# A change to a kernel

A Trainium2 kernel in Tile for eight cores. Each change is traced through the code before it is run; then its result is given, and at the end why.

## The inputs

From the reference program:

~~~python
kernel_name = 'mk_sandwich_d1_jaxref_r8_e9f66d'
~~~

The reference program's inputs, by name, type and shape, before any split over the cores:

~~~text
L0_attn_x: bfloat16 [1, 2048, 256]
L0_attn_wq_codes: bfloat16 [256, 2048]
L0_attn_wq_scales: bfloat16 [8, 2048]
L0_attn_bq: bfloat16 [2048]
L0_attn_wk_codes: bfloat16 [256, 2048]
L0_attn_wk_scales: bfloat16 [8, 2048]
L0_attn_bk: bfloat16 [2048]
L0_attn_wv_codes: bfloat16 [256, 2048]
L0_attn_wv_scales: bfloat16 [8, 2048]
L0_attn_bv: bfloat16 [2048]
L0_attn_wo_codes: bfloat16 [2048, 256]
L0_attn_wo_scales: bfloat16 [64, 256]
L0_attn_bo: bfloat16 [256]
L0_ffn_Wr: bfloat16 [256, 8]
L0_ffn_Wg: bfloat16 [8, 256, 176]
L0_ffn_Wu: bfloat16 [8, 256, 176]
L0_ffn_Wd: bfloat16 [8, 176, 256]
~~~

## The kernel

This version passes the check below.

~~~python
from contextlib import ExitStack
import numpy as np
import concourse.bass as bass
import concourse.tile as tile
from concourse import mybir
ACT = mybir.ActivationFunctionType
ALU = mybir.AluOpType
F32 = mybir.dt.float32
BF16 = mybir.dt.bfloat16
F16 = mybir.dt.float16
_ALL8 = ("core_a", "core_b", "hbm")
S, D, I, E = 2048, 256, 176, 8
NCH = 4
NT = S // 128
EI = E * I
NB = EI // 128
R_LO, R_HI = 2.0 ** -15, 1.0
GROUPS = [list(range(8))]
SCALE = 1.0 / float(np.sqrt(128.0))
EPS = 1e-5
def input_shard_spec():
    return {
        "L0_attn_wq_codes": (None, _ALL8), "L0_attn_wq_scales": (None, _ALL8), "L0_attn_bq": (_ALL8,),
        "L0_attn_wk_codes": (None, _ALL8), "L0_attn_wk_scales": (None, _ALL8), "L0_attn_bk": (_ALL8,),
        "L0_attn_wv_codes": (None, _ALL8), "L0_attn_wv_scales": (None, _ALL8), "L0_attn_bv": (_ALL8,),
        "L0_attn_wo_codes": (_ALL8, None), "L0_attn_wo_scales": (_ALL8, None),
    }
def kernel(tc: tile.TileContext, ins: dict, outs: list) -> None:
    nc = tc.nc
    out = outs[0][0]
    g = {k[3:]: v for k, v in ins.items()}
    x = g["attn_x"][0]
    with ExitStack() as ctx:
        const = ctx.enter_context(tc.sbuf_pool(name="const", bufs=1))
        work = ctx.enter_context(tc.sbuf_pool(name="work", bufs=2))
        ppool = ctx.enter_context(tc.sbuf_pool(name="ppool", bufs=2))
        pp = ctx.enter_context(tc.sbuf_pool(name="pp", bufs=1))
        small = ctx.enter_context(tc.sbuf_pool(name="small", bufs=4))
        ps_s = ctx.enter_context(tc.psum_pool(name="ps_s", bufs=2))
        ps_o = ctx.enter_context(tc.psum_pool(name="ps_o", bufs=1))
        ps_m = ctx.enter_context(tc.psum_pool(name="ps_m", bufs=2))
        ctx.enter_context(tc.manual_schedule())
        warm = const.tile([128, 512], F16, name="warm")
        nc.vector.memset(warm[:], 0.0)
        mhalf = const.tile([128, 4], F32, name="mhalf")
        nc.gpsimd.memset(mhalf[:], -0.5)
        epst = const.tile([128, 1], F32, name="epst")
        nc.gpsimd.memset(epst[:], EPS)
        tab = const.tile([128, 1], F32, name="tab")
        x_sb = const.tile([128, NT, D], BF16, name="x_sb")
        xv = x.rearrange("(c p j) d -> c p j d", c=NCH, j=4)
        W, bias = {}, {}
        def load_codes(n, dq):
            codes = const.tile([128, 2, 256], BF16, name=f"{n}_codes_sb")
            dq.dma_start(out=codes[:], in_=g[f"attn_{n}_codes"].rearrange("(k p) f -> p k f", p=128))
            W[n] = (const.tile([128, 2, 256], BF16, name=f"{n}_sb"), codes)
        def load_scl(n, dq):
            scl = const.tile([128, 2, 256], BF16, name=f"{n}_scl_sb")
            sc = g[f"attn_{n}_scales"].rearrange("(k b) f -> b k f", b=4)
            for k in range(2):
                dq.dma_start(out=scl[:, k, :], in_=sc[:, k, :].unsqueeze(1).broadcast_to([4, 32, 256]))
            W[n] += (scl,)
        def dequant(n, eng):
            w, codes, scl = W[n]
            eng.tensor_tensor(w[:], codes[:], scl[:], ALU.mult)
            W[n] = w
        def load_b(n, dq):
            t = const.tile([128, 2], BF16, name=f"{n}_raw")
            dq.dma_start(out=t[:], in_=g[f"attn_{n}"].rearrange("(h p) -> p h", p=128))
            bias[n] = (const.tile([128, 2], F32, name=f"{n}_f"), t)
        nc.sync.dma_start(out=x_sb[:, 0:2, :], in_=xv[0][:, 0:2, :])
        nc.sync.dma_start(out=x_sb[:, 2:4, :], in_=xv[0][:, 2:4, :])
        load_codes("wk", nc.sync)
        nc.scalar.activation(tab[:], mhalf[:, 0:1], ACT.Exp)
        load_scl("wk", nc.scalar)
        nc.sync.dma_start(out=x_sb[:, 4:8, :], in_=xv[1])
        load_codes("wq", nc.sync)
        load_scl("wq", nc.scalar)
        load_b("bk", nc.sync)
        load_b("bq", nc.sync)
        load_codes("wv", nc.sync)
        load_scl("wv", nc.sync)
        nc.sync.dma_start(out=x_sb[:, 8:12, :], in_=xv[2])
        nc.sync.dma_start(out=x_sb[:, 12:16, :], in_=xv[3])
        load_codes("wo", nc.sync)
        load_scl("wo", nc.sync)
        load_b("bv", nc.sync)
        bo_sb = const.tile([128, D], BF16, name="bo_sb")
        nc.sync.dma_start(out=bo_sb[:], in_=g["attn_bo"].rearrange("(o d) -> o d", o=1).broadcast_to([128, D]))
        wr = const.tile([128, 2, E], BF16, name="wr")
        nc.sync.dma_start(out=wr[:], in_=g["ffn_Wr"].rearrange("(k p) e -> p k e", p=128))
        sel_np = np.zeros((128, 195), np.float16)
        for p in range(128):
            sel_np[p, 4 * (p % 16) + 67] = 1.0
        sel = const.tile([128, 195], F16, name="sel")
        nc.sync.dma_start(out=sel[:], in_=nc.inline_tensor(sel_np, name="sel_c")[:, :])
        esel_np = np.zeros((E, EI), np.float16)
        for e in range(E):
            esel_np[e, e * I:(e + 1) * I] = 0.5
        esel = const.tile([E, EI], F16, name="esel")
        nc.sync.dma_start(out=esel[:], in_=nc.inline_tensor(esel_np, name="esel_c")[:, :])
        pid = nc.sync.partition_id()
        xr = x.rearrange("(c r m) d -> r c m d", c=NCH, r=8)[bass.ds(pid, 1)][0]
        xo_pair = const.tile([128, D], BF16, name="xo_pair")
        xo_one = [const.tile([64, D], BF16, name=f"xo{c}") for c in (2, 3)]
        for c in range(2):
            nc.sync.dma_start(out=xo_pair[64 * c:64 * c + 64, :], in_=xr[c])
            nc.sync.dma_start(out=xo_one[c][:], in_=xr[2 + c])
        wg = const.tile([128, 2, EI], BF16, name="wg")
        wu = const.tile([128, 2, EI], BF16, name="wu")
        for t, n in ((wg, "ffn_Wg"), (wu, "ffn_Wu")):
            for k in range(2):
                nc.sync.dma_start(out=t[:, k, :].rearrange("p (e i) -> p e i", e=E),
                                  in_=g[n][:, 128 * k:128 * k + 128, :].rearrange("e p i -> p e i"))
        wd = const.tile([128, NB, D], BF16, name="wd")
        nc.sync.dma_start(out=wd[:], in_=g["ffn_Wd"].rearrange("e i d -> (e i) d").rearrange("(b p) d -> p b d", p=128))
        ident = const.tile([128, 128], F16, name="ident")
        nc.gpsimd.memset(ident[:], 0.0)
        nc.gpsimd.affine_select(out=ident[:], in_=ident[:], compare_op=ALU.not_equal, fill=1.0, base=0,
                                pattern=[[-1, 128]], channel_multiplier=1)
        ones = const.tile([128, 128], F16, name="ones")
        nc.gpsimd.memset(ones[:], 1.0)
        ones32 = const.tile([128, 1], F32, name="ones32")
        nc.gpsimd.memset(ones32[:], 1.0)
        okf = const.tile([128, NCH, 2, 8], F32, name="okf")
        def warm_up(k):
            ps = ps_s.tile([128, 512], F32, name="wu", tag="s")
            for i in range(k):
                nc.tensor.matmul(ps[:], lhsT=warm[:, :128], rhs=warm[:], start=True, stop=True)
        xnT = const.tile([128, 2, S], F16, name="xnT")
        qT = const.tile([128, 2, S], F16, name="qT")
        kT = const.tile([128, 2, S], F16, name="kT")
        v = const.tile([128, NT, 2, 129], F16, name="v")
        nc.gpsimd.memset(v[:, :, :, 128:129], 1.0)
        lns = {}
        def ln_stats(q, t0, t1, last=True):
            if q not in lns:
                lns[q] = [small.tile([128, 4, 6], F32, name="st", tag="st"), small.tile([128, 4, 2], F32, name="mv", tag="mv"),
                          small.tile([128, 4], F32, name="rs", tag="rs"), work.tile([128, 4, D], F16, name="xn", tag="xn")]
            st, mv, rs, xn = lns[q]
            for jj in range(t0, t1):
                nc.vector.bn_stats(st[:, jj, :], x_sb[:, 4 * q + jj, :])
            if not last:
                return
            if q:
                t0, t1 = 0, 4
            for jj in range(t0, t1):
                nc.vector.bn_aggr(mv[:, jj, :], st[:, jj, :])
            nc.vector.tensor_scalar(rs[:, t0:t1], mv[:, t0:t1, 1], EPS, None, ALU.add)
            nc.gpsimd.tensor_tensor(rs[:, t0:t1], rs[:, t0:t1], mhalf[:, t0:t1], ALU.pow)
        def ln_apply(q, t0, t1, eng):
            st, mv, rs, xn = lns[q]
            for jj in range(t0, t1):
                eng.tensor_scalar(xn[:, jj, :], x_sb[:, 4 * q + jj, :], mv[:, jj, 0:1], rs[:, jj:jj + 1], ALU.subtract, ALU.mult)
        def transp(q):
            xn = lns[q][3]
            for k in range(2):
                tp = ps_m.tile([128, 512], F16, name="tp", tag="m")
                for jj in range(4):
                    nc.tensor.transpose(tp[:, 128 * jj:128 * jj + 128], xn[:, jj, 128 * k:128 * k + 128], ident[:])
                (nc.vector.tensor_copy if k else nc.scalar.copy)(xnT[:, k, 512 * q:512 * q + 512], tp[:])
        def proj(dst, w, b, h, c, eng="v"):
            ps = ps_m.tile([128, 512], F32, name="pj", tag="m")
            for k in range(2):
                nc.tensor.matmul(ps[:], lhsT=W[w][:, k, 128 * h:128 * h + 128], rhs=xnT[:, k, 512 * c:512 * c + 512], start=k == 0, stop=k == 1)
            d = dst[:, h, 512 * c:512 * c + 512]
            if eng == "v":
                nc.vector.tensor_scalar(d, ps[:], bias[b][:, h:h + 1], None, ALU.add)
            else:
                nc.scalar.activation(d, ps[:], ACT.Identity, bias=bias[b][:, h:h + 1])
        def kproj(h, c, eng="v"):
            proj(kT, "wk", "bk", h, c, eng)
        def qproj(h, c, eng="v"):
            proj(qT, "wq", "bq", h, c, eng)
        def vproj(j2, eng):
            ps = ps_m.tile([128, 2, 256], F32, name="pv", tag="m")
            for jj in range(2):
                for k in range(2):
                    j = 2 * j2 + jj
                    nc.tensor.matmul(ps[:, jj, :], lhsT=xnT[:, k, 128 * j:128 * j + 128], rhs=W["wv"][:, k, :], start=k == 0, stop=k == 1)
            (nc.vector.tensor_copy if eng == "v" else nc.scalar.copy)(v[:, 2 * j2:2 * j2 + 2, :, :128], ps[:].rearrange("p j (h d) -> p j h d", h=2))
        bias_o = const.tile([128, D], F32, name="bias_o")
        bias16 = const.tile([128, 2, D], F16, name="bias16")
        bvr = const.tile([128, 2, 128], BF16, name="bvr")
        def mk_bvr():
            nc.gpsimd.tensor_copy(bias["bv"][0][:], bias["bv"][1][:])
            for h in range(2):
                nc.vector.tensor_scalar(bvr[:, h, :], ones[:], bias["bv"][0][:, h:h + 1], None, ALU.mult)
        def mk_bias_o():
            ps = ps_m.tile([128, 512], F32, name="bo", tag="m")
            for h in range(2):
                nc.tensor.matmul(ps[:, :D], lhsT=bvr[:, h, :], rhs=W["wo"][:, h, :], start=h == 0, stop=h == 1)
            nc.vector.scalar_tensor_tensor(bias_o[:], bo_sb[:], 0.125, ps[:, :D], ALU.mult, ALU.add)
            for i in range(2):
                nc.gpsimd.tensor_copy(bias16[:, i, :], bias_o[:])
        seg = {}
        def open_seg(s_i):
            seg[s_i] = dict(P=ppool.tile([128, NT, 512], F16, name="P", tag="P"))
        def qk(step, nmT=None):
            s_i, gi = divmod(step, 8)
            c, h = divmod(s_i, 2)
            if gi == 0:
                open_seg(s_i)
            P = seg[s_i]["P"]
            s = ps_s.tile([128, 2, 512], F32, name="s", tag="s")
            for i in range(2):
                kb = 2 * gi + i
                nc.tensor.matmul(s[:, i, :], lhsT=kT[:, h, 128 * kb:128 * kb + 128], rhs=qT[:, h, 512 * c:512 * c + 512], start=True, stop=nmT is None)
                if nmT is not None:
                    nc.tensor.matmul(s[:, i, :], lhsT=ones[:2, :], rhs=nmT[:], start=False, stop=True)
            nc.scalar.activation(P[:, 2 * gi:2 * gi + 2, :], s[:], ACT.Exp, scale=SCALE)
        def pv(step):
            s_i, gi = divmod(step, 8)
            c, h = divmod(s_i, 2)
            sg = seg[s_i]
            if gi == 0:
                sg["o"] = [ps_o.tile([128, 2, 129], F32, name=f"o{b}", tag=f"o{b}") for b in range(2)]
            P = sg["P"]
            for b in range(2):
                for i in range(2):
                    kb = 2 * gi + i
                    for t in range(2):
                        q0 = 256 * b + 128 * t
                        nc.tensor.matmul(sg["o"][b][:, t, :], lhsT=P[:, kb, q0:q0 + 128], rhs=v[:, kb, h, :],
                                         start=kb == 0 and t == 0, stop=kb == NT - 1 and t == 1)
        ch = [dict() for _ in range(NCH)]
        def part_tile(c):
            ch[c]["part"] = work.tile([128, 4, D], F16, name="part", tag="part")
        def finish_o(s_i, split=False):
            sg = seg[s_i]
            c, h = divmod(s_i, 2)
            if h == 0:
                ch[c]["r"] = small.tile([128, 2, 4], F32, name="r", tag="r")
            r = ch[c]["r"]
            on = sg["on"] = work.tile([128, 4, 128], F16, name="on", tag="on")
            for b in range(2):
                nc.vector.reciprocal(r[:, h, 2 * b:2 * b + 2], sg["o"][b][:, :, 128])
            for b in range(1 if split else 2):
                nc.vector.tensor_tensor(on[:, 2 * b:2 * b + 2, :], sg["o"][b][:, :, :128],
                                        r[:, h, 2 * b:2 * b + 2].unsqueeze(2).broadcast_to([128, 2, 128]), ALU.mult)
            if split:
                for t in range(2, 4):
                    nc.scalar.activation(on[:, t, :], sg["o"][1][:, t - 2, :128], ACT.Copy, scale=r[:, h, t:t + 1])
        def turn_o(s_i, tail=False):
            sg = seg[s_i]
            oT = sg["oT"] = work.tile([128, 512], F16, name="oT", tag=f"oT{s_i % 2}")
            if not tail:
                tp = ps_m.tile([128, 512], F16, name="tpo", tag="m")
                for t in range(4):
                    nc.tensor.transpose(tp[:, 128 * t:128 * t + 128], sg["on"][:, t, :], ident[:])
                nc.vector.tensor_copy(oT[:], tp[:])
                return
            for b in range(2):
                tp = ps_s.tile([128, 256], F16, name="tpo", tag="s")
                for t in range(2):
                    nc.tensor.transpose(tp[:, 128 * t:128 * t + 128], sg["on"][:, 2 * b + t, :], ident[:])
                (nc.vector.tensor_copy if b == 0 else nc.scalar.copy)(oT[:, 256 * b:256 * b + 256], tp[:])
        def flags(c):
            r = ch[c]["r"]
            nc.gpsimd.tensor_scalar(okf[:, c, 0], r[:].rearrange("p h t -> p (h t)"), R_LO, None, ALU.is_ge)
            nc.gpsimd.tensor_scalar(okf[:, c, 1], r[:].rearrange("p h t -> p (h t)"), R_HI, None, ALU.is_le)
        def share_flags():
            okl = const.tile([128, 1], F32, name="okl")
            nc.vector.tensor_reduce(out=okl[:], in_=okf[:].rearrange("p c k t -> p (c k t)"), op=ALU.add, axis=mybir.AxisListType.X)
            oka = const.tile([128, 8, 1], F32, name="oka")
            with tc.collective(replica_groups=GROUPS, shared_outs=[oka[:]], sems=1) as cc:
                (rsem,) = cc.sems
                inc = cc.remote_dma_broadcast_einops(oka[:], okl[:], remote_sem=rsem, repeat="R p f -> S p R f")
                cc.wait_inc(rsem, inc, acquire=[oka[:]])
            return oka
        def count_flags(oka):
            okp = ps_m.tile([128, 512], F32, name="okp", tag="m")
            nc.tensor.matmul(okp[:1, :8], lhsT=ones32[:], rhs=oka[:, :, 0], start=True, stop=True)
            oks = const.tile([1, 1], mybir.dt.int32, name="oks")
            with nc.allow_low_precision("counts are small integers"):
                nc.vector.tensor_reduce(out=oks[:], in_=okp[:1, :8], op=ALU.add, axis=mybir.AxisListType.X)
            return oks
        def outproj(c, t2):
            ps = ps_m.tile([128, 2, 256], F32, name="op", tag="m")
            for i in range(2):
                t = 2 * t2 + i
                for h in range(2):
                    nc.tensor.matmul(ps[:, i, :], lhsT=seg[2 * c + h]["oT"][:, 128 * t:128 * t + 128], rhs=W["wo"][:, h, :], start=h == 0, stop=h == 1)
            nc.vector.tensor_tensor(ch[c]["part"][:, 2 * t2:2 * t2 + 2, :], ps[:],
                                    bias_o[:].unsqueeze(1).broadcast_to([128, 2, 256]), ALU.add)
        def outproj_tail(c, h):
            for t2 in range(2):
                if h == 0:
                    ch[c]["ps", t2] = ps_m.tile([128, 2, 256], F32, name="op", tag="m")
                ps = ch[c]["ps", t2]
                if h == 0:
                    nc.tensor.matmul(ps[:], lhsT=ident[:], rhs=bias16[:], start=True, stop=False)
                for i in range(2):
                    t = 2 * t2 + i
                    nc.tensor.matmul(ps[:, i, :], lhsT=seg[2 * c + h]["oT"][:, 128 * t:128 * t + 128], rhs=W["wo"][:, h, :],
                                     start=False, stop=h == 1 and i == 1)
                if h == 1:
                    (nc.scalar.copy if t2 else nc.vector.tensor_copy)(ch[c]["part"][:, 2 * t2:2 * t2 + 2, :], ps[:])
        def a2a(c):
            part = ch[c]["part"]
            recv = ch[c]["recv"] = work.tile([128, 4, D], F16, name="recv", tag="recv")
            with tc.collective(replica_groups=GROUPS, shared_outs=[recv[:]], sems=1) as cc:
                (rsem,) = cc.sems
                inc = cc.remote_dma_broadcast_einops(
                    recv[:].rearrange("p j d -> p (j d)"), part[:].rearrange("p j d -> p (j d)"),
                    remote_sem=rsem, rearrange="R (S p) f -> S (R p) f")
                cc.wait_inc(rsem, inc, acquire=[recv[:]])
        own = {}
        def own_stats(cs):
            n = 64 * len(cs)
            x_own = xo_pair if len(cs) == 2 else xo_one[cs[0] - 2]
            st = small.tile([n, 6], F32, name="sto", tag=f"sto{n}")
            mv = const.tile([n, 2], F32, name=f"mvo{cs[0]}")
            vxe = const.tile([n, 1], F32, name=f"vxe{cs[0]}")
            xc = const.tile([n, D], F32, name=f"xc{cs[0]}")
            nc.vector.bn_stats(st[:], x_own[:])
            nc.vector.bn_aggr(mv[:], st[:])
            nc.vector.tensor_scalar(vxe[:], mv[:, 1:2], EPS, None, ALU.add)
            nc.vector.tensor_scalar(xc[:], x_own[:], mv[:, 0:1], None, ALU.subtract)
            own[cs[0]] = (vxe, xc, mv)
        def post(cs, tail=False):
            n = 64 * len(cs)
            x_own = xo_pair if len(cs) == 2 else xo_one[cs[0] - 2]
            pa = ps_m.tile([128, 512], F32, name="pa", tag="m")
            for i, c in enumerate(cs):
                for jj in range(4):
                    o0 = 67 - jj - 64 * i
                    nc.tensor.matmul(pa[:n, :D], lhsT=sel[:, o0:o0 + n], rhs=ch[c]["recv"][:, jj, :],
                                     start=jj == 0 and i == 0, stop=jj == 3 and i == len(cs) - 1)
            def stats(src):
                st = small.tile([n, 6], F32, name="st2", tag=f"st2{n}")
                mv = small.tile([n, 2], F32, name="mv2", tag=f"mv2{n}")
                rs = small.tile([n, 1], F32, name="rs2", tag=f"rs2{n}")
                nc.vector.bn_stats(st[:], src)
                nc.vector.bn_aggr(mv[:], st[:])
                if tail:
                    nc.scalar.activation(rs[:], mv[:, 1:2], ACT.Abs_reciprocal_sqrt, bias=epst[:n, :])
                else:
                    nc.vector.tensor_scalar(rs[:], mv[:, 1:2], EPS, None, ALU.add)
                    nc.gpsimd.tensor_tensor(rs[:], rs[:], mhalf[:n, :1], ALU.pow)
                return mv, rs
            vxe, xc, mvo = own[cs[0]]
            mv, rs = stats(pa[:n, :D])
            cov2 = small.tile([n, 1], F32, name="cov2", tag=f"cov2{n}")
            rs2 = small.tile([n, 1], F32, name="rs3", tag=f"rs3{n}")
            x1c = pp.tile([n, D], F32, name="x1c", tag=f"x1c{n}")
            ac = pp.tile([n, D], F32, name="ac", tag=f"ac{n}")
            if tail:
                vm = small.tile([n, 1], F32, name="vm", tag=f"vm{n}")
                mrs = small.tile([n, 1], F32, name="mrs", tag=f"mrs{n}")
                nc.vector.scalar_tensor_tensor(ac[:], pa[:n, :D], 2.0 / D, xc[:], ALU.mult, ALU.mult, accum_out=cov2[:])
                nc.vector.scalar_tensor_tensor(vm[:], mv[:, 1:2], rs[:], cov2[:], ALU.mult, ALU.add)
                nc.scalar.activation(rs2[:], vm[:], ACT.Abs_reciprocal_sqrt, bias=vxe[:], scale=rs[:])
                nc.scalar.activation(tab[:], mhalf[:, 0:1], ACT.Silu)
                nc.vector.scalar_tensor_tensor(x1c[:], pa[:n, :D], rs[:], xc[:], ALU.mult, ALU.add)
                nc.vector.tensor_scalar(mrs[:], mv[:, 0:1], rs[:], None, ALU.mult)
                yield
                yield
                yield
                yield
                yield
            else:
                nc.vector.tensor_scalar(ac[:], pa[:n, :D], mv[:, 0:1], None, ALU.subtract)
                nc.vector.scalar_tensor_tensor(x1c[:], ac[:], 2.0 / D, xc[:], ALU.mult, ALU.mult, accum_out=cov2[:])
                yield
                yield
                yield
                nc.vector.scalar_tensor_tensor(rs2[:], mv[:, 1:2], rs[:], cov2[:], ALU.mult, ALU.add)
                nc.vector.scalar_tensor_tensor(rs2[:], rs2[:], rs[:], vxe[:], ALU.mult, ALU.add)
                nc.gpsimd.tensor_tensor(rs2[:], rs2[:], mhalf[:n, :1], ALU.pow)
                nc.vector.scalar_tensor_tensor(x1c[:], ac[:], rs[:], xc[:], ALU.mult, ALU.add)
                yield
                yield
            xn2 = pp.tile([n, D], F16, name="xn2", tag=f"xn2{n}")
            if tail:
                nc.vector.tensor_scalar(xn2[:], x1c[:], mrs[:], rs2[:], ALU.subtract, ALU.mult)
            else:
                nc.vector.tensor_scalar(xn2[:], x1c[:], rs2[:], None, ALU.mult)
            yield
            tp = ps_m.tile([128, 2, n], F16, name="tp2", tag="m")
            for k in range(2):
                nc.tensor.transpose(tp[:, k, :], xn2[:, 128 * k:128 * k + 128], ident[:n, :n])
            ob = pp.tile([n, D], BF16, name="ob", tag=f"ob{n}")
            xT = pp.tile([128, 2, n], F16, name="xT", tag=f"xT{n}")
            nc.vector.tensor_copy(xT[:], tp[:])
            x1 = pp.tile([n, D], F32, name="x1", tag=f"x1{n}")
            if not tail:
                nc.vector.scalar_tensor_tensor(x1[:], ac[:], rs[:], x_own[:], ALU.mult, ALU.add)
            yield
            yield
            pr = ps_m.tile([128, 512], F32, name="pr", tag="m")
            for k in range(2):
                nc.tensor.matmul(pr[:n, :E], lhsT=xT[:, k, :], rhs=wr[:, k, :], start=k == 0, stop=k == 1)
            lg = small.tile([n, E], F32, name="lg", tag=f"lg{n}")
            nc.vector.tensor_copy(lg[:], pr[:n, :E])
            m8 = small.tile([n, 8], F32, name="m8", tag=f"m8{n}")
            nc.vector.max(m8[:], lg[:])
            nm = small.tile([n, 1], F32, name="nm", tag=f"nm{n}")
            nc.vector.tensor_scalar(nm[:], m8[:, 0:1], m8[:, 1:2], -0.5, ALU.add, ALU.mult)
            ex = small.tile([n, E], F32, name="ex", tag=f"ex{n}")
            nc.scalar.activation(ex[:], lg[:], ACT.Tanh, bias=nm[:])
            nc.vector.memset(m8[:, 2:8], 3.0e38)
            rep = small.tile([n, E], F32, name="rep", tag=f"rep{n}")
            nc.vector.match_replace(rep[:], m8[:], lg[:], -3.0e38)
            nc.vector.tensor_scalar(rep[:], rep[:], -3.0e38, 1.0 if tail else 0.5, ALU.is_le, ALU.mult)
            cmb = small.tile([n, E], F16, name="cmb", tag=f"cmb{n}")
            h = pp.tile([128, NB, n], BF16, name="h", tag=f"h{n}")
            cT = small.tile([E, n], F16, name="cT", tag=f"cT{n}")
            def combine():
                nc.vector.scalar_tensor_tensor(cmb[:], ex[:], 1.0, rep[:], ALU.add, ALU.mult)
            def comb_t():
                tpc = ps_m.tile([128, n], F16, name="tpc", tag="m")
                nc.tensor.transpose(tpc[:E, :], cmb[:], ident[:n, :n])
                nc.vector.tensor_copy(cT[:], tpc[:E, :])
            def gate_up(b0, b1):
                nb = b1 - b0
                gu = ps_m.tile([128, 2, 256], F32, name="gu", tag="m")
                for i, w in ((0, wg), (1, wu)):
                    for b in range(b0, b1):
                        for k in range(2):
                            nc.tensor.matmul(gu[:, i, (b - b0) * n:(b - b0 + 1) * n], lhsT=w[:, k, 128 * b:128 * b + 128], rhs=xT[:, k, :], start=k == 0, stop=k == 1)
                th = pp.tile([128, nb * n], BF16, name="th", tag=f"th{nb * n}")
                nc.scalar.activation(th[:], gu[:, 0, :nb * n], ACT.Tanh, scale=0.5)
                return gu, th
            def spread(b0, b1):
                pc = ps_m.tile([128, 512], F32, name="pc", tag="m")
                for b in range(b0, b1):
                    nc.tensor.matmul(pc[:, (b - b0) * n:(b - b0 + 1) * n], lhsT=esel[:, 128 * b:128 * b + 128], rhs=cT[:], start=True, stop=True)
                return pc
            if tail:
                rounds = ((0, 6), (6, 11))
                nn = [(b1 - b0) * n for b0, b1 in rounds]
                gs, us, t1s = [], [], []
                for ri, (b0, b1) in enumerate(rounds):
                    for w, lst, pool, tag in ((wg, gs, ps_s, "s"), (wu, us, ps_o, f"o{ri}")):
                        t = pool.tile([128, 512], F32, name="gu", tag=tag)
                        for b in range(b0, b1):
                            for k in range(2):
                                nc.tensor.matmul(t[:, (b - b0) * n:(b - b0 + 1) * n], lhsT=w[:, k, 128 * b:128 * b + 128], rhs=xT[:, k, :], start=k == 0, stop=k == 1)
                        lst.append(t)
                    t1s.append(pp.tile([128, nn[ri]], BF16, name="t1", tag=f"t1{nn[ri]}"))
                wt = ps_m.tile([128, 512], F32, name="wu", tag="m")
                def warm_o(k, ps):
                    for i in range(k):
                        nc.tensor.matmul(ps[:], lhsT=warm[:, :128], rhs=warm[:], start=True, stop=True)
                for ri in range(2):
                    nc.scalar.activation(t1s[ri][:], gs[ri][:, :nn[ri]], ACT.Silu)
                combine()
                warm_o(1, wt)
                comb_t()
                nc.scalar.activation(tab[:], mhalf[:, 0:1], ACT.Abs_reciprocal_sqrt)
                nc.gpsimd.tensor_scalar(x1[:], x1c[:], mvo[:, 0:1], mrs[:], ALU.add, ALU.subtract)
                for ri in range(2):
                    nc.vector.tensor_tensor(t1s[ri][:], t1s[ri][:], us[ri][:, :nn[ri]], ALU.mult)
                for ri, (b0, b1) in enumerate(rounds):
                    pc = spread(b0, b1)
                    nc.vector.tensor_tensor(h[:, b0:b1, :].rearrange("p b n -> p (b n)"), t1s[ri][:], pc[:, :nn[ri]], ALU.mult)
            else:
                combine()
                yield
                comb_t()
                yield
                nb = 256 // n
                for b0 in range(0, NB, nb):
                    b1 = min(NB, b0 + nb)
                    nn = (b1 - b0) * n
                    gu, th = gate_up(b0, b1)
                    t1 = pp.tile([128, nn], F32, name="t1", tag=f"t1f{nn}")
                    nc.vector.scalar_tensor_tensor(t1[:], th[:], 1.0, gu[:, 0, :nn], ALU.add, ALU.mult)
                    nc.vector.tensor_tensor(t1[:], t1[:], gu[:, 1, :nn], ALU.mult)
                    yield
                    pc = spread(b0, b1)
                    nc.vector.tensor_tensor(h[:, b0:b1, :].rearrange("p b n -> p (b n)"), t1[:], pc[:, :nn], ALU.mult)
                    yield
                    yield
            py = ps_m.tile([128, 512], F32, name="py", tag="m")
            if tail:
                warm_o(1, py)
            for b in range(NB):
                nc.tensor.matmul(py[:n, :D], lhsT=h[:, b, :], rhs=wd[:, b, :], start=b == 0, stop=b == NB - 1)
            mv, rs = stats(py[:n, :D])
            yc = pp.tile([n, D], F32, name="yc", tag=f"yc{n}")
            nc.vector.tensor_scalar(yc[:], py[:n, :D], mv[:, 0:1], None, ALU.subtract)
            yield
            yield
            nc.vector.scalar_tensor_tensor(ob[:], yc[:], rs[:], x1[:], ALU.mult, ALU.add)
            yield
            every = pp.tile([n, 8, D], BF16, name="every", tag=f"every{n}")
            with tc.collective(replica_groups=GROUPS, shared_outs=[every[:]], sems=1) as cc:
                (rsem,) = cc.sems
                inc = cc.remote_dma_broadcast_einops(every[:], ob[:], remote_sem=rsem, repeat="R p f -> S p R f")
                cc.wait_inc(rsem, inc, acquire=[every[:]])
            yield
            yield
            for i, c in enumerate(cs):
                nc.sync.dma_start(out=out.rearrange("(c r m) d -> c m r d", c=NCH, r=8)[c], in_=every[64 * i:64 * i + 64])
        warm_up(14)
        ln_stats(0, 0, 2)
        ln_stats(0, 2, 4)
        for n in ("bk", "bq"):
            nc.gpsimd.tensor_copy(bias[n][0][:], bias[n][1][:])
        bias["bk"], bias["bq"] = bias["bk"][0], bias["bq"][0]
        ln_apply(0, 0, 2, nc.vector)
        ln_stats(1, 0, 1, False)
        ln_apply(0, 2, 4, nc.vector)
        dequant("wk", nc.vector)
        dequant("wq", nc.vector)
        ln_stats(1, 1, 2, False)
        transp(0)
        kproj(0, 0, "a")
        ln_stats(1, 2, 4)
        qproj(0, 0, "v")
        A = {k: [] for k in range(64)}
        B = {k: [] for k in range(64)}
        PRE = [lambda: ln_apply(1, 0, 4, nc.vector), lambda: ln_stats(2, 0, 2, False), lambda: transp(1), lambda: qk(1),
               lambda: ln_stats(2, 2, 4), lambda: kproj(0, 1, "a"), lambda: vproj(0, "a"), lambda: ln_stats(3, 0, 3, False)]
        B[0] = [lambda: vproj(1, "a"), lambda: ln_apply(2, 0, 4, nc.vector)]
        A[1] = [lambda: transp(2)]
        B[1] = [lambda: ln_stats(3, 3, 4), lambda: kproj(0, 2, "a"), lambda: vproj(2, "v")]
        A[2] = [lambda: vproj(3, "v"), lambda: ln_apply(3, 0, 4, nc.vector)]
        B[2] = [lambda: transp(3)]
        A[3] = [lambda: kproj(0, 3, "a")]
        B[3] = [lambda: vproj(4, "v")]
        A[4] = [lambda: qproj(1, 0, "v")]
        B[4] = [lambda: vproj(5, "v")]
        A[5] = [lambda: kproj(1, 0, "v")]
        B[5] = [lambda: vproj(6, "v")]
        A[6] = [lambda: vproj(7, "v")]
        B[6] = [lambda: dequant("wo", nc.gpsimd)]
        A[7] = [lambda: kproj(1, 1, "v")]
        B[8] = [lambda: kproj(1, 2, "v")]
        A[10] = [lambda: kproj(1, 3, "v"), mk_bvr]
        B[12] = [mk_bias_o]
        for i, cs in enumerate(((0, 1), (2,), (3,))):
            B[18 + 2 * i].append(lambda cs=cs: own_stats(cs))
        for c in range(1, NCH):
            for h in range(2):
                A[16 * c + 8 * h - 4].append(lambda c=c, h=h: qproj(h, c))
        for s_i in range(7):
            e = 8 * s_i + 7
            B[e].insert(0, lambda s_i=s_i: finish_o(s_i))
            B[e + 1].append(lambda s_i=s_i: turn_o(s_i))
        for c in range(NCH - 1):
            e = 16 * c + 15
            A[e + 2].append(lambda c=c: (flags(c), part_tile(c)))
            B[e + 2].append(lambda c=c: outproj(c, 0))
            A[e + 3].append(lambda c=c: outproj(c, 1))
            A[e + 3].append(lambda c=c: a2a(c))
        chains = [[37, post((0, 1))], [52, post((2,))]]
        def advance(step, after=False):
            for i, t in enumerate(chains):
                if step < 64 and (step % 8 == 7 and not after or step % 8 == 6 and after):
                    continue
                if t[0] <= step and t[1] is not None and next(t[1], StopIteration) is StopIteration:
                    t[1] = None
        dequant("wv", nc.gpsimd)
        qk(0)
        for f in PRE:
            f()
        for step in range(64):
            if step < 62:
                qk(step + 2)
            for f in A[step]:
                f()
            advance(step)
            pv(step)
            for f in B[step]:
                f()
            advance(step, True)
        c2 = chains[1][1]
        finish_o(7, split=True)
        flags(3)
        part_tile(3)
        oka = share_flags()
        outproj_tail(3, 0)
        turn_o(7, tail=True)
        outproj_tail(3, 1)
        a2a(3)
        if c2 is not None:
            for _ in c2:
                pass
        nc.scalar.activation(tab[:], mhalf[:, 0:1], ACT.Abs_reciprocal_sqrt)
        warm_up(6)
        post3 = post((3,), tail=True)
        next(post3)
        warm_up(8)
        oks = count_flags(oka)
        for _ in post3:
            pass
        n_ok = nc.values_load(oks[0:1, 0:1], min_val=0, max_val=8 * 128 * 64)
        def neg_max(c, h):
            tr = ps_m.tile([128, 512], F32, name="tr", tag="m")
            for t in range(4):
                q0 = 512 * c + 128 * t
                mx = small.tile([128, 2], F32, name="mx", tag="mx")
                for half in range(2):
                    s = ps_s.tile([128, 2, 512], F32, name="s", tag="s")
                    for i in range(2):
                        k0 = 512 * (2 * half + i)
                        nc.tensor.matmul(s[:, i, :], lhsT=qT[:, h, q0:q0 + 128], rhs=kT[:, h, k0:k0 + 512], start=True, stop=True)
                    nc.vector.tensor_reduce(out=mx[:, half:half + 1], in_=s[:].rearrange("p a b -> p (a b)"), op=ALU.max, axis=mybir.AxisListType.X)
                nm = small.tile([128, 1], F32, name="nmx", tag="nmx")
                nc.vector.tensor_scalar(nm[:], mx[:, 0:1], mx[:, 1:2], -1.0, ALU.max, ALU.mult)
                hl = small.tile([128, 2], BF16, name="hl", tag="hl")
                nc.vector.tensor_copy(hl[:, 0:1], nm[:])
                nc.vector.tensor_tensor(hl[:, 1:2], nm[:], hl[:, 0:1], ALU.subtract)
                nc.tensor.matmul(tr[:2, 128 * t:128 * t + 128], lhsT=hl[:], rhs=ident[:], start=True, stop=True)
            nmT = small.tile([2, 512], BF16, name="nmT", tag="nmT")
            nc.vector.tensor_copy(nmT[:], tr[:2, :])
            return nmT
        with tc.If(n_ok < 8 * 128 * 64):
            for c in range(NCH):
                for h in range(2):
                    s_i = 2 * c + h
                    nmT = neg_max(c, h)
                    for step in range(8 * s_i, 8 * s_i + 8):
                        qk(step, nmT)
                        pv(step)
                    finish_o(s_i)
                    turn_o(s_i)
                part_tile(c)
                outproj(c, 0)
                outproj(c, 1)
                a2a(c)
                if c > 0:
                    for _ in post((0, 1) if c == 1 else (c,)):
                        pass
~~~

## The check

Each version is built for the chip and then run in the instruction-level simulator with its race detector on. The run must end, and the outputs must be finite and agree with the reference within bounds. A version can fail by a data race, a semaphore race, a deadlock, NaN or inf, wrong values, a read of memory that it has not written, or a refusal by the build. The simulator fills memory that was never written with NaN and refuses most reads of bytes that still belong to an earlier tile. Tile gives a tile its slot at its first write; tiles of one tag take their slots in the order in which the code first writes them, while other ready work may be reordered; a deadlock over slots is found when the kernel is built. The race detector takes semaphore waits and drains, with what follows from them, as order. Queue order serves between TensorE's matmuls and transposes, except in the row-tile case below; on another engine it does not order a compute instruction's write after an earlier compute instruction's read, whatever the distance. It also counts as data races, when nothing orders them, two engines on one PSUM bank and 32-partition quadrant, reads included; two matmuls from different row tiles of one tiling mode into one bank and quadrant; and two Pool instructions in which different Q7 cores both read or both write the same 16 partitions, the cores being counted from each operand's start partition. A wait on an engine's compute instruction covers its earlier compute instructions. Most reads of SBUF or PSUM bytes last written under another tensor's name are refused, padding included.

## Change 1, to the kernel above

~~~diff
--- before.py
+++ after.py
@@ -269,7 +269,7 @@
                 cc.wait_inc(rsem, inc, acquire=[oka[:]])
             return oka
         def count_flags(oka):
-            okp = ps_m.tile([128, 512], F32, name="okp", tag="m")
+            okp = ps_o.tile([128, 512], F32, name="okp", tag="o0")
             nc.tensor.matmul(okp[:1, :8], lhsT=ones32[:], rhs=oka[:, :, 0], start=True, stop=True)
             oks = const.tile([1, 1], mybir.dt.int32, name="oks")
             with nc.allow_low_precision("counts are small integers"):
@@ -320,6 +320,7 @@
             own[cs[0]] = (vxe, xc, mv)
         def post(cs, tail=False):
             n = 64 * len(cs)
+            sfx = f"{n}t" if tail else f"{n}"
             x_own = xo_pair if len(cs) == 2 else xo_one[cs[0] - 2]
             pa = ps_m.tile([128, 512], F32, name="pa", tag="m")
             for i, c in enumerate(cs):
@@ -343,8 +344,8 @@
             mv, rs = stats(pa[:n, :D])
             cov2 = small.tile([n, 1], F32, name="cov2", tag=f"cov2{n}")
             rs2 = small.tile([n, 1], F32, name="rs3", tag=f"rs3{n}")
-            x1c = pp.tile([n, D], F32, name="x1c", tag=f"x1c{n}")
-            ac = pp.tile([n, D], F32, name="ac", tag=f"ac{n}")
+            x1c = pp.tile([n, D], F32, name="x1c", tag=f"x1c{sfx}")
+            ac = pp.tile([n, D], F32, name="ac", tag=f"ac{sfx}")
             if tail:
                 vm = small.tile([n, 1], F32, name="vm", tag=f"vm{n}")
                 mrs = small.tile([n, 1], F32, name="mrs", tag=f"mrs{n}")
@@ -355,10 +356,6 @@
                 nc.vector.scalar_tensor_tensor(x1c[:], pa[:n, :D], rs[:], xc[:], ALU.mult, ALU.add)
                 nc.vector.tensor_scalar(mrs[:], mv[:, 0:1], rs[:], None, ALU.mult)
                 yield
-                yield
-                yield
-                yield
-                yield
             else:
                 nc.vector.tensor_scalar(ac[:], pa[:n, :D], mv[:, 0:1], None, ALU.subtract)
                 nc.vector.scalar_tensor_tensor(x1c[:], ac[:], 2.0 / D, xc[:], ALU.mult, ALU.mult, accum_out=cov2[:])
@@ -371,7 +368,7 @@
                 nc.vector.scalar_tensor_tensor(x1c[:], ac[:], rs[:], xc[:], ALU.mult, ALU.add)
                 yield
                 yield
-            xn2 = pp.tile([n, D], F16, name="xn2", tag=f"xn2{n}")
+            xn2 = pp.tile([n, D], F16, name="xn2", tag=f"xn2{sfx}")
             if tail:
                 nc.vector.tensor_scalar(xn2[:], x1c[:], mrs[:], rs2[:], ALU.subtract, ALU.mult)
             else:
@@ -380,15 +377,15 @@
             tp = ps_m.tile([128, 2, n], F16, name="tp2", tag="m")
             for k in range(2):
                 nc.tensor.transpose(tp[:, k, :], xn2[:, 128 * k:128 * k + 128], ident[:n, :n])
-            ob = pp.tile([n, D], BF16, name="ob", tag=f"ob{n}")
-            xT = pp.tile([128, 2, n], F16, name="xT", tag=f"xT{n}")
+            ob = pp.tile([n, D], BF16, name="ob", tag=f"ob{sfx}")
+            xT = pp.tile([128, 2, n], F16, name="xT", tag=f"xT{sfx}")
             nc.vector.tensor_copy(xT[:], tp[:])
-            x1 = pp.tile([n, D], F32, name="x1", tag=f"x1{n}")
+            x1 = pp.tile([n, D], F32, name="x1", tag=f"x1{sfx}")
             if not tail:
                 nc.vector.scalar_tensor_tensor(x1[:], ac[:], rs[:], x_own[:], ALU.mult, ALU.add)
+                yield
             yield
-            yield
-            pr = ps_m.tile([128, 512], F32, name="pr", tag="m")
+            pr = ps_o.tile([128, 512], F32, name="pr", tag="o1") if tail else ps_m.tile([128, 512], F32, name="pr", tag="m")
             for k in range(2):
                 nc.tensor.matmul(pr[:n, :E], lhsT=xT[:, k, :], rhs=wr[:, k, :], start=k == 0, stop=k == 1)
             lg = small.tile([n, E], F32, name="lg", tag=f"lg{n}")
@@ -404,7 +401,7 @@
             nc.vector.match_replace(rep[:], m8[:], lg[:], -3.0e38)
             nc.vector.tensor_scalar(rep[:], rep[:], -3.0e38, 1.0 if tail else 0.5, ALU.is_le, ALU.mult)
             cmb = small.tile([n, E], F16, name="cmb", tag=f"cmb{n}")
-            h = pp.tile([128, NB, n], BF16, name="h", tag=f"h{n}")
+            h = pp.tile([128, NB, n], BF16, name="h", tag=f"h{sfx}")
             cT = small.tile([E, n], F16, name="cT", tag=f"cT{n}")
             def combine():
                 nc.vector.scalar_tensor_tensor(cmb[:], ex[:], 1.0, rep[:], ALU.add, ALU.mult)
@@ -439,14 +436,13 @@
                                 nc.tensor.matmul(t[:, (b - b0) * n:(b - b0 + 1) * n], lhsT=w[:, k, 128 * b:128 * b + 128], rhs=xT[:, k, :], start=k == 0, stop=k == 1)
                         lst.append(t)
                     t1s.append(pp.tile([128, nn[ri]], BF16, name="t1", tag=f"t1{nn[ri]}"))
-                wt = ps_m.tile([128, 512], F32, name="wu", tag="m")
                 def warm_o(k, ps):
                     for i in range(k):
                         nc.tensor.matmul(ps[:], lhsT=warm[:, :128], rhs=warm[:], start=True, stop=True)
                 for ri in range(2):
                     nc.scalar.activation(t1s[ri][:], gs[ri][:, :nn[ri]], ACT.Silu)
                 combine()
-                warm_o(1, wt)
+                yield
                 comb_t()
                 nc.scalar.activation(tab[:], mhalf[:, 0:1], ACT.Abs_reciprocal_sqrt)
                 nc.gpsimd.tensor_scalar(x1[:], x1c[:], mvo[:, 0:1], mrs[:], ALU.add, ALU.subtract)
@@ -456,7 +452,9 @@
                     pc = spread(b0, b1)
                     nc.vector.tensor_tensor(h[:, b0:b1, :].rearrange("p b n -> p (b n)"), t1s[ri][:], pc[:, :nn[ri]], ALU.mult)
             else:
+                yield
                 combine()
+                yield
                 yield
                 comb_t()
                 yield
@@ -464,6 +462,8 @@
                 for b0 in range(0, NB, nb):
                     b1 = min(NB, b0 + nb)
                     nn = (b1 - b0) * n
+                    if cs[0] == 2 and b1 == NB:
+                        yield "hold"
                     gu, th = gate_up(b0, b1)
                     t1 = pp.tile([128, nn], F32, name="t1", tag=f"t1f{nn}")
                     nc.vector.scalar_tensor_tensor(t1[:], th[:], 1.0, gu[:, 0, :nn], ALU.add, ALU.mult)
@@ -475,17 +475,29 @@
                     yield
             py = ps_m.tile([128, 512], F32, name="py", tag="m")
             if tail:
+                yield
                 warm_o(1, py)
             for b in range(NB):
                 nc.tensor.matmul(py[:n, :D], lhsT=h[:, b, :], rhs=wd[:, b, :], start=b == 0, stop=b == NB - 1)
-            mv, rs = stats(py[:n, :D])
-            yc = pp.tile([n, D], F32, name="yc", tag=f"yc{n}")
-            nc.vector.tensor_scalar(yc[:], py[:n, :D], mv[:, 0:1], None, ALU.subtract)
-            yield
-            yield
+            yc = pp.tile([n, D], F32, name="yc", tag=f"yc{sfx}")
+            if tail:
+                mv, rs = stats(py[:n, :D])
+                nc.vector.tensor_scalar(yc[:], py[:n, :D], mv[:, 0:1], None, ALU.subtract)
+            else:
+                yield
+                st = small.tile([n, 6], F32, name="st2", tag=f"st2{n}")
+                mv = small.tile([n, 2], F32, name="mv2", tag=f"mv2{n}")
+                rs = small.tile([n, 1], F32, name="rs2", tag=f"rs2{n}")
+                nc.vector.bn_stats(st[:], py[:n, :D])
+                yield
+                nc.vector.bn_aggr(mv[:], st[:])
+                nc.vector.tensor_scalar(rs[:], mv[:, 1:2], EPS, None, ALU.add)
+                nc.gpsimd.tensor_tensor(rs[:], rs[:], mhalf[:n, :1], ALU.pow)
+                yield
+                nc.vector.tensor_scalar(yc[:], py[:n, :D], mv[:, 0:1], None, ALU.subtract)
+                yield
             nc.vector.scalar_tensor_tensor(ob[:], yc[:], rs[:], x1[:], ALU.mult, ALU.add)
-            yield
-            every = pp.tile([n, 8, D], BF16, name="every", tag=f"every{n}")
+            every = pp.tile([n, 8, D], BF16, name="every", tag=f"every{sfx}")
             with tc.collective(replica_groups=GROUPS, shared_outs=[every[:]], sems=1) as cc:
                 (rsem,) = cc.sems
                 inc = cc.remote_dma_broadcast_einops(every[:], ob[:], remote_sem=rsem, repeat="R p f -> S p R f")
@@ -547,12 +559,17 @@
             A[e + 3].append(lambda c=c: outproj(c, 1))
             A[e + 3].append(lambda c=c: a2a(c))
         chains = [[37, post((0, 1))], [52, post((2,))]]
+        held = set()
         def advance(step, after=False):
             for i, t in enumerate(chains):
                 if step < 64 and (step % 8 == 7 and not after or step % 8 == 6 and after):
                     continue
-                if t[0] <= step and t[1] is not None and next(t[1], StopIteration) is StopIteration:
-                    t[1] = None
+                if t[0] <= step and t[1] is not None and i not in held:
+                    y = next(t[1], StopIteration)
+                    if y is StopIteration:
+                        t[1] = None
+                    elif y == "hold":
+                        held.add(i)
         dequant("wv", nc.gpsimd)
         qk(0)
         for f in PRE:
@@ -567,6 +584,10 @@
             for f in B[step]:
                 f()
             advance(step, True)
+            if step >= 59:
+                advance(step, True)
+        while 1 not in held:
+            advance(64)
         c2 = chains[1][1]
         finish_o(7, split=True)
         flags(3)
@@ -576,15 +597,26 @@
         turn_o(7, tail=True)
         outproj_tail(3, 1)
         a2a(3)
-        if c2 is not None:
-            for _ in c2:
-                pass
+        next(c2)
         nc.scalar.activation(tab[:], mhalf[:, 0:1], ACT.Abs_reciprocal_sqrt)
-        warm_up(6)
+        next(c2)
         post3 = post((3,), tail=True)
         next(post3)
-        warm_up(8)
+        next(c2)
+        next(c2)
+        warm_up(6)
+        next(post3)
+        next(c2)
+        next(post3)
         oks = count_flags(oka)
+        next(c2)
+        next(post3)
+        next(post3)
+        next(c2)
+        next(post3)
+        next(c2)
+        for _ in c2:
+            pass
         for _ in post3:
             pass
         n_ok = nc.values_load(oks[0:1, 0:1], min_val=0, max_val=8 * 128 * 64)
~~~

### Trace

1. Hunks in order.
- `okp` moves from `ps_m` tag "m" to `ps_o` tag "o0".
- `sfx` gives the tail its own `pp` tags: x1c, ac, xn2, ob, xT, x1, h, yc, every.
- Four tail yields go after `mrs`, and one after `xT`.
- The tail's `pr` moves to `ps_o` tag "o1".
- `wt` and its warm matmul go, and a yield stands between `combine()` and `comb_t()`.
- The non-tail path gets yields around `combine()` and `yield "hold"` before the last round for `cs[0] == 2`.
- The tail gets a yield before `warm_o(1, py)`. The non-tail `py` statistics are split over yields, so `py` lives across them. The yield before `every` goes.
- `advance` learns `held`, steps from 59 advance an extra time, and a `while` loop follows.
- The end of the kernel interleaves `next(c2)` and `next(post3)` by hand.

2. Does a bare `next` raise StopIteration? Non-tail segments are: N1 `pa`; N2 and N3 empty; N4 `rs2`/`x1c`; N5 empty; N6 `xn2`; N7 `tp`, `xT`, `x1`; N8 empty; N9 router up to the yield before `combine()`; N10 combine; N11 empty; N12 `comb_t`. Each round then has three yields. For n=64, nb=4 gives rounds (0,4), (4,8), (8,11). N13 to N18 cover two rounds, and N19 returns "hold". After it: #1 `gate_up(8,11)`, #2 spread, #3 empty, #4 `py` matmuls, #5 `bn_stats`, #6 aggregate and pow, #7 `yc`, #8 `ob` and the collective, #9 empty, #10 the output DMA and the end. The written calls on c2 before `for _ in c2` number eight, so none raises.

3. The tail: p1 through `mrs`, p2 `xn2`, p3 `tp`/`xT`, p4 router, gate/up, Silu and combine, p5 `comb_t`, `x1`, spreads and the `py` tile() call, p6 `py` matmuls to the collective. There are six explicit calls and six yields reached, with one more yield before the output. This closes too.

4. Does chain 0 finish before the end, since only `c2` is drained? With n=128, nb=2 there are 6 rounds, 18 yields, so N30 ends the rounds. N31 is `py`, N32 to N34 statistics and `yc`, N35 the collective, N36 empty, N37 the end. Advances from step 37: 2 at step 37, 1 at 38, 1 at 39, 12 over 40–45 (16), 2 over 46–47 (18), 12 over 48–53 (30), one each at 54 and 55 (32), 2 each at 56 and 57 (36). N37 falls in step 58. It ends, and its output DMA is issued.

5. When is chain 1 held? Steps 52–53 give 4, 54–55 give 2 (6), 56–58 give 6 (12), 59 and 60 give 3 each (18), and the first call in 61 is N19, "hold". `held` then contains 1, later calls skip it, and the `while` loop does not run. Its `recv` comes from `a2a(2)` in `A[50]`, before step 52.

6. Can `py` held across yields deadlock the two "m" slots? Chain 0's `py` is written at step 54 (N31) and last read by `yc` at step 56 after (N34). Between them stand chain 1's N7 `tp2` at step 56 and `turn_o(6)`'s `tpo` in `B[56]`. `tp2` takes the other slot and is freed by `tensor_copy(xT[:], tp[:])`, which precedes `tpo` in the code. `tpo` can then take that freed slot. Its copy to `oT` on VectorE stands before `yc` and needs nothing from `yc`. This rests on a slot being taken from those that are free; with strict rotation `tpo` would wait on `yc`, which stands behind its own reader, and the build would find a cycle. Slots come from a free pool, so no cycle forms here.

7. The same for c2's `py`, written at #4 and last read at #7. Between: p3's `tp2`, p5's `tpc`, `pc` for (0,6), `pc` for (6,11). Each has its VectorE reader in the same segment, before the next first write, so one slot serves them in turn. p1's `pa` stands before #4 and all its readers are in p1. Tail `py` is only written in p6, after #7. At no point are two "m" tiles both held over a third.

8. The "o" banks. o0: segment 7's output, `okp`, tail `us[0]`. o1: segment 7's output, `pr`, `us[1]`. Segment 7's readers are all in `finish_o(7, split=True)`. `okp` is read by the reduce inside `count_flags`, issued before p4. `pr` is read by `nc.vector.tensor_copy(lg[:], pr[:n, :E])` before the `us` loop. Bufs is 1 and every tile fits one bank. The PSUM total stays 4+2+2 banks.

9. The "s" tag in the tail: `warm_up(6)` writes one tile that nothing reads, then `gs` takes two, read by Silu. No "s" tile is requested between. The removed `wt` fed no reader, so no value is lost. `warm_o(1, py)` is followed by `start=b == 0`, whose `first_mm` clears the bits and overwrites; the Trainium skill's PSUM page gives this.

10. Do c2 and post3 share single-slot tiles while interleaved? The `pp` tiles living across segments (x1c, xn2, xT, x1, h, ob, yc, every) have separate tags through `sfx`. th and t1f tags belong to non-tail only; tail `t1` uses t1384 and t1320. Shared `small` tags have four slots: `rs264` sees c2 twice and post3 twice, four tiles. `rs` of c2 is written at #6 and read at #8 with p6's tile in its own slot. Chain 0 and chain 1 share th256 and t1f256, but chain 1's N13 is at step 59, after chain 0 ended.

11. Values: non-tail `rs` used for `x1` is read in N7, before the name is rebound to the second statistics. `rs` for `ob` is the new one. Tail `x1` is written on Pool in p5, before `ob` in p6. `ob` = `yc`·`rs`+`x1` as before. All new operands are of kinds legal on their engines; Pool touches only SBUF.

12. Space: the new tags add 1024·4 + 512·2 + 256 + 1408 + 4096 = 10880 bytes per partition. A rough total (const about 83 KB, work 18 KB, P 33 KB, pp about 39 KB, small a few) stays near 180 KB, well under 208.

13. Collectives: post3's goes out at p6, before c2's at #8, in the same order on every core, with distinct `every64t` and `every64`. No core waits on a different order. In the `If`, "hold" is simply consumed by the `for`, and posts run one after another.

14. Weighing: no fault was found. The riskiest new access is `py` read across yields while other "m" tiles pass; the line `tensor_copy(xT[:], tp[:])`, standing before the next "m" write, closes it. The remaining doubt is a slot cycle at the build. The forecast is a pass.

Verdict before the run: it passes the check (chance of passing: 82 in 100).

### Result

The version passed the check.

## Why change 1 passed

A near version deadlocked:

~~~text
concourse.bass_interp.DeadlockException: Deadlock detected!
Tile x1_1862 (needed by I-1942, InstTensorScalarPtr from kernel.py::448) is waiting for a slot of tag 'x164' of pool 'pp' (bufs=1); all of that tag's slots are held by x1_1557.
Tile yc_1974 (needed by I-1981, InstTensorScalarPtr from kernel.py::485) is waiting for a slot of tag 'yc64' of pool 'pp' (bufs=1); all of that tag's slots are held by yc_1842.
If the tiles on a line above must be live at the same time, raise bufs= for their tag or give some of them another tag.
[cut]
~~~

From that version to this one (the hunks that bear on the fault; 8 others are left out):

~~~diff
--- before.py
+++ after.py
@@ -321,4 +321,5 @@
         def post(cs, tail=False):
             n = 64 * len(cs)
+            sfx = f"{n}t" if tail else f"{n}"
             x_own = xo_pair if len(cs) == 2 else xo_one[cs[0] - 2]
             pa = ps_m.tile([128, 512], F32, name="pa", tag="m")
@@ -377,13 +378,13 @@
             for k in range(2):
                 nc.tensor.transpose(tp[:, k, :], xn2[:, 128 * k:128 * k + 128], ident[:n, :n])
-            ob = pp.tile([n, D], BF16, name="ob", tag=f"ob{n}")
-            xT = pp.tile([128, 2, n], F16, name="xT", tag=f"xT{n}")
+            ob = pp.tile([n, D], BF16, name="ob", tag=f"ob{sfx}")
+            xT = pp.tile([128, 2, n], F16, name="xT", tag=f"xT{sfx}")
             nc.vector.tensor_copy(xT[:], tp[:])
-            x1 = pp.tile([n, D], F32, name="x1", tag=f"x1{n}")
+            x1 = pp.tile([n, D], F32, name="x1", tag=f"x1{sfx}")
             if not tail:
                 nc.vector.scalar_tensor_tensor(x1[:], ac[:], rs[:], x_own[:], ALU.mult, ALU.add)
                 yield
             yield
-            pr = ps_m.tile([128, 512], F32, name="pr", tag="m")
+            pr = ps_o.tile([128, 512], F32, name="pr", tag="o1") if tail else ps_m.tile([128, 512], F32, name="pr", tag="m")
             for k in range(2):
                 nc.tensor.matmul(pr[:n, :E], lhsT=xT[:, k, :], rhs=wr[:, k, :], start=k == 0, stop=k == 1)
@@ -480,5 +480,5 @@
             for b in range(NB):
                 nc.tensor.matmul(py[:n, :D], lhsT=h[:, b, :], rhs=wd[:, b, :], start=b == 0, stop=b == NB - 1)
-            yc = pp.tile([n, D], F32, name="yc", tag=f"yc{n}")
+            yc = pp.tile([n, D], F32, name="yc", tag=f"yc{sfx}")
             if tail:
                 mv, rs = stats(py[:n, :D])
~~~

The change runs the end of chain `c2` and the tail `post3` alternately, so two `post` generators with n=64 are live together. Pool `pp` has bufs=1, so under the old tags any tile that lives across a yield could block its twin.

The line that keeps it right is `sfx = f"{n}t" if tail else f"{n}"`, used for x1, yc, xT, h, ob and the rest.

The near version still wrote `tag=f"x1{n}"` and `tag=f"yc{n}"`. Its message shows both waits: x1_1862 waits for 'x164', held by x1_1557, and yc_1974 waits for 'yc64', held by yc_1842. x1_1557 is c2's, since no other instance with n=64 comes before the tail, and it is read last by c2's `ob` line; x1_1862 is the tail's, written by `nc.gpsimd.tensor_scalar(x1[:], ...)`, which the calls printed for this version issue before c2's `ob`. Each holder can then be freed only by c2's `ob`, which is queued on VectorE behind the tail's `yc` and `ob`, and the tail's `ob` reads both waiting tiles. The rule is that a tag's slots are shared and a holder frees only after its last use; the message shows the sharing and the holding.

Change 1's diff also moves `okp` and the tail's `pr` off `ps_m` tag "m", drops `wt`, and issues `count_flags` before the end of c2 and after the tail's `xT` copy, where it stood after c2 and after the tail's `mrs`. The printed part of the message names none of these; whether each was needed is not run.

On a chip. No chip run of this version is shown, and a pass in the simulator leaves that open.

The trace in hindsight. The forecast was right. Step 10 decided it: c2 and the tail share no single-slot `pp` tile.

Step 8 says "every tile fits one bank. The PSUM total stays 4+2+2 banks"; the total is right, since each "s" tile of [128, 2, 512] F32 takes 4096 bytes, two banks, and the sentence covers only the o tags.

Step 13 is right in "post3's goes out at p6, before c2's at #8": in the written calls c2's #8 is the eighth `next(c2)`, after the sixth `next(post3)`, so p6 does precede it.

Step 12's "near 180 KB" is an estimate; the pass shows only that the tiles fit. Step 6's reliance on free slots rather than rotation is borne out by the pass.

To carry over. When two generator instances with the same shape are interleaved, list each bufs=1 tag whose tile lives across a yield and check that the instances do not share it.
